# A change to a kernel

A Trainium2 kernel in raw Bass. Each change is traced through the code before it is run; then its result is given, and at the end why.

## The inputs

From the reference program:

~~~python
kernel_name = 'mk_dlrm_tower_d1_rec_r8_92a173'
~~~

The reference program's inputs, by name, type and shape:

~~~text
dense_ctx: float32 [1024, 16]
ids: int32 [1024, 39]
tbl_0: float32 [125000, 16]
tbl_1: float32 [125000, 16]
tbl_2: float32 [125000, 16]
tbl_3: float32 [1000, 16]
tbl_4: float32 [125000, 16]
tbl_5: float32 [1250, 16]
tbl_6: float32 [12500, 16]
tbl_7: float32 [12500, 16]
tbl_8: float32 [1000, 16]
tbl_9: float32 [125000, 16]
tbl_10: float32 [1250, 16]
tbl_11: float32 [1000, 16]
tbl_12: float32 [1000, 16]
tbl_13: float32 [1250, 16]
tbl_14: float32 [1250, 16]
tbl_15: float32 [1250, 16]
tbl_16: float32 [125000, 16]
tbl_17: float32 [12500, 16]
tbl_18: float32 [12500, 16]
tbl_19: float32 [125000, 16]
tbl_20: float32 [1250, 16]
tbl_21: float32 [12500, 16]
tbl_22: float32 [1250, 16]
tbl_23: float32 [1250, 16]
tbl_24: float32 [1250, 16]
tbl_25: float32 [1250, 16]
tbl_26: float32 [125000, 16]
tbl_27: float32 [12500, 16]
tbl_28: float32 [125000, 16]
tbl_29: float32 [1250, 16]
tbl_30: float32 [12500, 16]
tbl_31: float32 [125000, 16]
tbl_32: float32 [1250, 16]
tbl_33: float32 [1000, 16]
tbl_34: float32 [125000, 16]
tbl_35: float32 [125000, 16]
tbl_36: float32 [1250, 16]
tbl_37: float32 [1000, 16]
tbl_38: float32 [125000, 16]
W_top1: float32 [400, 512]
b_top1: float32 [512]
W_top2: float32 [512, 256]
b_top2: float32 [256]
W_top3: float32 [256, 1]
L0_rec_W0: float32 [128, 1521]
L0_rec_b0: float32 [128]
L0_rec_W1: float32 [128, 4992]
L0_rec_b1: float32 [128]
L0_rec_W2: float32 [128, 4992]
L0_rec_b2: float32 [128]
~~~

## The kernel

This version passes the check below. Lines that stand in the diff are not repeated here, as marked.

~~~python
from contextlib import ExitStack
import numpy as np
import concourse.bass as bass
from concourse import mybir
F32 = mybir.dt.float32
F32R = mybir.dt.float32r
I32 = mybir.dt.int32
U32 = mybir.dt.uint32
ALU = mybir.AluOpType
ACT = mybir.ActivationFunctionType
AX = mybir.AxisListType
P = 128
NF = 39
D = 16
H = 128
B = 1024
GROUP = 128
GROUPS = B // GROUP
BLOCK = 32
BLOCKS = GROUP // BLOCK
COLS = BLOCK * D
TILE = P // D
TILES = BLOCK // TILE
PAIRS = TILES // 2
CHUNKS = 10
STEPS = PAIRS * CHUNKS
SHIFTS = NF // 2 + 1
ROWS0 = 3 * NF
CHUNKS0 = -(-SHIFTS // 3)
NP2 = NF + 1
FIELDS = [range(4 * c, min(4 * c + 4, NF)) for c in range(CHUNKS)]
ACT_CHUNKS = (1, 3, 5, 7, 9)
TERMS = sum(len(FIELDS[c]) for c in ACT_CHUNKS)
DVE_UPTO, ACT_UPTO = [0], [0]
for c, f in enumerate(FIELDS):
# ... lines 36 to 47 stand in the diff
    return (2 * c + q) % PARTS
def rows0(c):
    return NF * len(shifts0(c))
def build(nc, t):
    ctx = ExitStack()
    with ctx:
        def sb(name, shape, dt=F32):
            return ctx.enter_context(nc.sbuf_tensor(name, shape, dt))
        def ps(name, shape):
            return ctx.enter_context(nc.psum_tensor(name, shape, F32))
        def sem(name):
            return ctx.enter_context(nc.semaphore(name))
# ... lines 60 to 67 stand in the diff
        bias1 = sb("bias1", [P, H])
        bias2 = sb("bias2", [P, 1])
        bias2_sum = sb("bias2_sum", [P, 1])
        wt1 = sb("wt1", [P, 3, 512])
        wt1_dense = sb("wt1_dense", [D, 512])
        wt2 = sb("wt2", [P, 4, 256])
        wt3 = sb("wt3", [P, 2])
        bt1 = sb("bt1", [P, 4])
        bt2 = sb("bt2", [P, 2])
        ids = sb("ids", [P, NF], I32)
        gathered = sb("gathered", [P, NF, D])
        e_rows = sb("e_rows", [P, D, ROWS0])
        x0 = sb("x0", [ROWS0, COLS])
# ... lines 81 to 91 stand in the diff
        z_top = sb("z_top", [P, 3, GROUP])
        dense = sb("dense", [D, GROUP])
        h1 = sb("h1", [P, 4, GROUP])
        h2 = sb("h2", [P, 2, GROUP])
        y = sb("y", [1, GROUP])
        parts = [ps(f"part{i}", [P, 512]) for i in range(PARTS)]
        ps_x1 = ps("ps_x1", [P, 512])
        ps_misc = ps("ps_misc", [P, 512])
        ps_top = ps("ps_top", [P, 512])
        s_w1 = sem("w1_loaded")
        s_w0 = sem("w0_loaded")
        s_const = sem("constants_loaded")
        s_top_w = sem("top_weights_loaded")
        s_ids = sem("ids_loaded")
        s_gathered = sem("tables_gathered")
# ... lines 107 to 112 stand in the diff
        s_turned = sem("x0_turned")
        s_x0 = sem("x0_ready")
        s_turned_t = sem("x0_t_turned")
        s_x0t = sem("x0_t_ready")
# ... lines 117 to 122 stand in the diff
        s_x1lo = sem("x1_lo_ready")
        s_z0 = sem("z0_ready")
        s_part = sem("part_full")
        s_acc = sem("vector_terms_added")
        s_term = sem("scalar_terms_ready")
        s_tree = sem("gpsimd_sums")
        s_folds = sem("vector_folds")
        s_x2 = sem("x2_ready")
        s_p2 = sem("pair_sums_done")
        s_p2out = sem("pair_sums_stored")
        s_ztop = sem("z_top_copies")
        s_z2 = sem("z2_done")
        s_z2out = sem("z2_stored")
        s_dense = sem("dense_loaded")
        s_h1 = sem("h1_done")
        s_h1out = sem("h1_stored")
        s_h2 = sem("h2_done")
        s_h2out = sem("h2_stored")
        s_y = sem("y_done")
        s_yout = sem("y_copied")
        s_stored = sem("y_written")
        s_met = sem("transposes_begun")
        s_begun = sem("gathers_begun")
        def some(count):
            return not isinstance(count, int) or count > 0
        def tile(q, n):
            return slice((2 * n + q) * P, (2 * n + q + 1) * P)
        block = ctx.enter_context(nc.Block())
        @block.sync
        def _(sp):
            sp.dma_start(ids[:], t["ids"][0:GROUP, :]).then_inc(s_ids, 16)
            sp.dma_start(ident[:], t["ident"]).then_inc(s_const, 16)
            sp.dma_start(own_row[:], t["own_row"]).then_inc(s_const, 16)
            sp.dma_start(bias0[:], t["b0"]).then_inc(s_const, 16)
# ... lines 157 to 164 stand in the diff
            sp.dma_start(wt2[:], t["wt2"]).then_inc(s_top_w, 16)
            sp.dma_start(wt3[:], t["wt3"]).then_inc(s_top_w, 16)
            sp.dma_start(bt1[:], t["bt1"]).then_inc(s_top_w, 16)
            sp.dma_start(bt2[:], t["bt2"]).then_inc(s_top_w, 16)
            def shift(m):
                sp.wait_ge(s_x0, m + 1)
                for c in range(CHUNKS0):
# ... lines 172 to 197 stand in the diff
        @block.gpsimd
        def _(pool):
            def gather(fields):
                for f in fields:
                    pool.indirect_dma_start(
                        out=gathered[:, f, :], out_offset=None, in_=t[f"tbl_{f}"],
                        in_offset=bass.IndirectOffsetOnAxis(ap=ids[:, f:f + 1].bitcast(U32), axis=0),
                    ).then_inc(s_gathered, 16)
            def spread(par, m):
                pool.wait_ge(s_x0t, m + 1)
                if some(TILES * (m - 1)):
                    pool.wait_ge(s_p2, TILES * (m - 1))
                for i in range(TILES):
                    ins = pool.tensor_tensor(
                        x0_blocks[par][:, i, 0:NF, :],
                        x0_t[par][:, i, :].unsqueeze(2).to_broadcast([P, NF, TILE]),
# ... lines 214 to 240 stand in the diff
            pool.wait_ge(s_const, 16 * 5)
            for par in range(2):
# ... lines 243 to 267 stand in the diff
                act.wait_ge(s_gathered, (g + 1) * NF * 16)
                if some(BLOCKS * g):
                    act.wait_ge(s_turned, BLOCKS * g)
                act.activation(e_rows[:].rearrange("p d (r j) -> p d r j", r=3),
                               gathered[:].rearrange("p j d -> p d j").unsqueeze(2).to_broadcast([P, D, 3, NF]),
                               ACT.Copy).then_inc(s_erows, 1)
            def store_x0(m):
                act.wait_ge(s_turned, m + 1)
                if some(CHUNKS0 * m):
# ... lines 277 to 282 stand in the diff
                               ACT.Copy).then_inc(s_x0t, 1)
            def store_x1(par, m):
                act.wait_ge(s_l0, CHUNKS0 * (m + 1))
                if some(m):
                    act.wait_ge(s_z0, m)
                act.activation(x1_hi[par][:], ps_x1[:], ACT.Identity, bias=bias0[:]).then_inc(s_x1hi, 1)
                act.activation(x1[:], ps_x1[:], ACT.Identity, bias=bias0[:]).then_inc(s_x1, 1)
            def store_pair_sums(i, col):
                act.wait_ge(s_p2, i + 1)
                act.activation(pair_sums[:, :, bass.ds(col, TILE)],
                               ps_misc[:, 0:NP2 * TILE].rearrange("p (j b) -> p j b", b=TILE),
                               ACT.Copy).then_inc(s_p2out, 1)
            def multiply(v, c, p, par):
                for q in range(2):
                    act.wait_ge(s_part, 2 * v + 1 + q)
                    for n, j in enumerate(FIELDS[c]):
                        act.activation(terms[p][q][:, ACT_UPTO[c] // 2 + n, :], parts[bank(c, q)][:, n * H:(n + 1) * H],
                                       ACT.Copy, scale=x0_t[par][:, 2 * p + q, j:j + 1]).then_inc(s_term, 1)
            def store_z1(g):
                act.wait_ge(s_p2out, (g + 1) * GROUP // TILE)
                act.activation(z_top[:, 1, :], pair_sums[:, NF, :], ACT.Copy).then_inc(s_ztop, 1)
            def store_z2(g):
                act.wait_ge(s_z2, g + 1)
                act.activation(z_top[:, 2, :], ps_top[:, 0:GROUP], ACT.Identity,
                               bias=bias2_sum[:]).then_inc(s_z2out, 1)
            def store_h1(g):
                act.wait_ge(s_h1, g + 1)
                for i in range(4):
                    act.activation(h1[:, i, :], ps_top[:, i * GROUP:(i + 1) * GROUP], ACT.Relu,
                                   bias=bt1[:, i:i + 1]).then_inc(s_h1out, 1)
            def store_h2(g):
                act.wait_ge(s_h2, g + 1)
                for i in range(2):
                    act.activation(h2[:, i, :], ps_top[:, i * GROUP:(i + 1) * GROUP], ACT.Relu,
                                   bias=bt2[:, i:i + 1]).then_inc(s_h2out, 1)
            def store_y(g):
                act.wait_ge(s_y, g + 1)
                if some(16 * g):
                    act.wait_ge(s_stored, 16 * g)
                act.activation(y[:], ps_top[0:1, 0:GROUP], ACT.Copy).then_inc(s_yout, 1)
            act.wait_ge(s_const, 16 * 5)
            act.mul(bias2_sum[:], bias2[:], float(D)).then_inc(s_b2, 1)
            act.wait_ge(s_b2, 1)
            act.wait_ge(s_w1, 16)
# ... lines 327 to 333 stand in the diff
                    n = BLOCKS * g + blk
                    more = not (last and blk == BLOCKS - 1)
                    for s in range(STEPS):
# ... lines 337 to 355 stand in the diff
                            act.wait_ge(s_z0, n + 1)
                            if not first:
                                act.wait_ge(s_h1, g)
                            act.activation(z_top[:, 0, :], z0[:], ACT.Copy).then_inc(s_ztop, 1)
                        if not first:
                            if blk == 0 and s == 18:
                                store_z2(g - 1)
                            if blk == 1 and s == TOP1_AT[-1] + 1:
                                store_h1(g - 1)
                            if blk == 2 and s == 11:
                                store_h2(g - 1)
                            if blk == 3 and s == 8:
                                store_y(g - 1)
            group(0, True, False)
            with act.Fori(1, GROUPS - 1) as g:
                group(g, False, False)
            group(GROUPS - 1, False, True)
            for q in range(2):
                store_pair_sums(B // TILE - 2 + q, GROUP - (2 - q) * TILE)
            store_z1(GROUPS - 1)
            store_z2(GROUPS - 1)
            store_h1(GROUPS - 1)
            store_h2(GROUPS - 1)
            store_y(GROUPS - 1)
        @block.vector
        def _(dve):
            def product(m, c):
                k = CHUNKS0 * m + c
# ... lines 384 to 395 stand in the diff
                dve.tensor_tensor(x1_lo[par][:], x1[:], x1_hi[par][:].bitcast(F32),
                                  ALU.subtract).then_inc(s_x1lo, 1)
# ... lines 398 to 407 stand in the diff
                    dve.wait_ge(s_acc, PER_PAIR * (u + 1) - 1 + q)
                    dve.tensor_tensor(x[:, 12:16, :], x[:, 12:16, :], x[:, 16:20, :], ALU.add).then_inc(s_folds, 1)
            def add_terms(u, c, p, par):
                k = PER_PAIR * u + DVE_UPTO[c]
                for n, j in enumerate(FIELDS[c]):
                    for q in range(2):
                        if n == 0:
                            dve.wait_ge(s_part, 2 * (CHUNKS * u + c) + 1 + q)
                        if c or n:
                            dve.wait_ge(s_acc, k + 2 * n + q - 1)
                        total = terms[p][q][:, TERMS, :]
                        dve.scalar_tensor_tensor(
                            out=total, in0=parts[bank(c, q)][:, n * H:(n + 1) * H],
# ... lines 421 to 431 stand in the diff
            dve.wait_ge(s_x0t, 1)
            def group(g, first, last):
                for blk in range(BLOCKS):
                    n = BLOCKS * g + blk
                    more = not (last and blk == BLOCKS - 1)
                    for s in range(STEPS):
                        p, c = divmod(s, CHUNKS)
                        if c not in ACT_CHUNKS:
# ... lines 440 to 452 stand in the diff
                                dve.wait_ge(s_ztop, 2 * g + 1)
                            sum_x1(n + 1, BLOCK * ((blk + 1) % BLOCKS))
            group(0, True, False)
            with dve.Fori(1, GROUPS - 1) as g:
                group(g, False, False)
            group(GROUPS - 1, False, True)
            fold_late(PAIRS * BLOCKS * GROUPS - 1, 1)
        @block.tensor
        def _(pe):
            def turn_x0(blk, m):
# ... lines 463 to 470 stand in the diff
                    ins = pe.transpose(ps_misc[0:ROWS0, d * BLOCK:(d + 1) * BLOCK], e_rows[r, d, :], ident[r, r])
# ... lines 472 to 489 stand in the diff
                f = slice(FIELDS[c][0], FIELDS[c][-1] + 1)
                for q in range(2):
                    q2 = 1 - q
                    back = (PARTS + 1 - 2 * q) // 2
                    c2, u2 = (c - back) % CHUNKS, u - (c < back)
                    if c2 in ACT_CHUNKS:
                        count = 2 * TERMS * u2 + ACT_UPTO[c2 + 1] - len(FIELDS[c2]) * (1 - q2)
                        if some(count):
                            pe.wait_ge(s_term, count)
                    else:
                        count = PER_PAIR * u2 + DVE_UPTO[c2 + 1] - 1 + q2
                        if some(count):
                            pe.wait_ge(s_acc, count)
                    out = parts[bank(c, q)][:, 0:w]
                    hi = x1_hi[par][:, tile(q, p)]
                    lo = x1_lo[par][:, tile(q, p)]
                    pe.matmul(out, hi, w1_hi[:, f, :], start=True, stop=False)
                    pe.matmul(out, hi, w1_lo[:, f, :], start=False, stop=False)
                    if c == 0 and p == 0 and q == 0:
                        pe.wait_ge(s_x1lo, u // PAIRS + 1 if isinstance(u, int) else block_count[0])
                    pe.matmul(out, lo, w1_hi[:, f, :], start=False, stop=True).then_inc(s_part, 1)
            def sum_pairs(i, par, k, p, q, m):
                pe.wait_ge(s_x2, i + 1)
                if some(i):
                    pe.wait_ge(s_p2out, i)
                pe.matmul(ps_misc[:, 0:NP2 * TILE], terms[p][q][:, 0, :],
                          x0_blocks[par][:, k, :, :].rearrange("p j b -> p (j b)"), start=True,
                          stop=True).then_inc(s_p2, 1)
            def z2(g, js):
                if js[0] == 0:
                    pe.wait_ge(s_p2out, (g + 1) * GROUP // TILE)
                    if some(g):
                        pe.wait_ge(s_yout, g)
                for j in js:
                    ins = pe.matmul(ps_top[:, 0:GROUP], w2[:, j, :], pair_sums[:, j, :], start=(j == 0),
                                    stop=(j == NF - 1))
                if js[-1] == NF - 1:
                    ins.then_inc(s_z2, 1)
            def top1(g, i, last):
                if i == 0:
                    pe.wait_ge(s_z2out, g + 1)
                    pe.wait_ge(s_ztop, 2 * g + 2)
                    pe.wait_ge(s_dense, 16 * (g + 1))
                out = ps_top[:, i * GROUP:(i + 1) * GROUP]
                for k in range(3):
                    pe.matmul(out, wt1[:, k, i * P:(i + 1) * P], z_top[:, k, :], start=(k == 0), stop=False)
                ins = pe.matmul(out, wt1_dense[:, i * P:(i + 1) * P], dense[:], start=False, stop=True)
                if i == 3:
                    ins.then_inc(s_h1, 1)
            def top2(g, i):
                if i == 0:
                    pe.wait_ge(s_h1out, 4 * (g + 1))
                for k in range(4):
                    ins = pe.matmul(ps_top[:, i * GROUP:(i + 1) * GROUP], wt2[:, k, i * P:(i + 1) * P],
                                    h1[:, k, :], start=(k == 0), stop=(k == 3))
                if i == 1:
                    ins.then_inc(s_h2, 1)
            def top3(g):
                pe.wait_ge(s_h2out, 2 * (g + 1))
                for k in range(2):
                    ins = pe.matmul(ps_top[0:1, 0:GROUP], wt3[:, k:k + 1], h2[:, k, :], start=(k == 0),
                                    stop=(k == 1))
                ins.then_inc(s_y, 1)
            erow_count = [1]
            block_count = [1]
# ... lines 555 to 563 stand in the diff
            Z2_STEP = 6
            def group(g, first, last):
                for blk in range(BLOCKS):
# ... lines 567 to 595 stand in the diff
                                top2(g - 1, (s - 5) // 2)
                            if blk == 3 and s == 5:
                                top3(g - 1)
                    if more:
                        pe.wait_ge(s_x1hi, n + 2)
            group(0, True, False)
            with pe.Fori(1, GROUPS - 1) as g:
                group(g, False, False)
            group(GROUPS - 1, False, True)
            g = GROUPS - 1
            for q in range(2):
                sum_pairs(B // TILE - 2 + q, 1, 2 + q, 1, q, 0)
            z2(g, range(NF))
            for i in range(4):
                top1(g, i, True)
            for i in range(2):
                top2(g, i)
            top3(g)
def kernel(**inputs):
    import concourse.bacc as bacc
    from concourse.bass_utils import run_bass_kernel_spmd as run
    x = {k: np.asarray(v) for k, v in inputs.items()}
    first = np.tile(np.arange(NF), 3 * CHUNKS0)
    shift = np.repeat(np.arange(3 * CHUNKS0), NF)
    second = (first + shift) % NF
    W0 = x["L0_rec_W0"].reshape(H, NF, NF)
    used = (shift < SHIFTS)[:, None]
    w0 = np.where(used, W0[:, first, second].T, np.float32(0))
    mirror = np.where(used & (shift > 0)[:, None], W0[:, second, first].T, np.float32(0))
    def chunks0(a):
        return a.reshape(CHUNKS0, ROWS0, H).transpose(1, 0, 2)
    arrays = {
        "ids": x["ids"],
        "dense": x["dense_ctx"].T,
        "ident": np.eye(P, dtype=np.float32),
        "own_row": np.repeat(np.eye(TILE, dtype=np.float32), D, axis=0),
        "w0": chunks0(w0),
        "w0_mirror": chunks0(mirror),
        "w1": x["L0_rec_W1"].reshape(H, NF, H).transpose(2, 1, 0),
        "w2": x["L0_rec_W2"].reshape(H, NF, H).transpose(2, 1, 0),
        "b0": x["L0_rec_b0"].reshape(H, 1),
        "b1": x["L0_rec_b1"].reshape(1, H),
        "b2": x["L0_rec_b2"].reshape(H, 1),
        "wt1": x["W_top1"][:3 * P].reshape(3, P, 512).transpose(1, 0, 2),
        "wt1_dense": x["W_top1"][3 * P:],
        "wt2": x["W_top2"].reshape(4, P, 256).transpose(1, 0, 2),
        "wt3": x["W_top3"].reshape(2, P).T,
        "bt1": x["b_top1"].reshape(4, P).T,
        "bt2": x["b_top2"].reshape(2, P).T,
    }
    arrays.update({f"tbl_{f}": x[f"tbl_{f}"] for f in range(NF)})
    nc = bacc.Bacc("TRN2", target_bir_lowering=False, num_devices=1)
    given, t = {}, {}
    for name, a in arrays.items():
        a = np.ascontiguousarray(a)
        given[f"in_{name}"] = a
        t[name] = nc.dram_tensor(f"in_{name}", a.shape, mybir.dt.from_np(a.dtype), kind="ExternalInput").ap()
    t["y"] = nc.dram_tensor("out_y", (1, B), F32, kind="ExternalOutput").ap()
    build(nc, t)
    r = run(nc, [given], core_ids=[0])
    return r.results[0]["out_y"].reshape(B, 1)
~~~

## The check

Each version is built for the chip and then run in the instruction-level simulator with its race detector on. The run must end, and the outputs must be finite and agree with the reference within bounds. A version can fail by a data race, a semaphore race, a deadlock, NaN or inf, wrong values, a read of memory that it has not written, or a refusal by the build. The simulator fills memory that was never written with NaN and refuses most reads of bytes that still belong to an earlier tile. The race detector takes semaphore waits and drains, with what follows from them, as order. Queue order serves between TensorE's matmuls and transposes, except in the row-tile case below; on another engine it does not order a compute instruction's write after an earlier compute instruction's read, whatever the distance. It also counts as data races, when nothing orders them, two engines on one PSUM bank and 32-partition quadrant, reads included; two matmuls from different row tiles of one tiling mode into one bank and quadrant; and two Pool instructions in which different Q7 cores both read or both write the same 16 partitions, the cores being counted from each operand's start partition. A wait on an engine's compute instruction covers its earlier compute instructions. Most reads of SBUF or PSUM bytes last written under another tensor's name are refused, padding included.

## Change 1, to the kernel above

~~~diff
--- before.py
+++ after.py
@@ -36,12 +36,14 @@
     DVE_UPTO.append(DVE_UPTO[-1] + 2 * len(f) * (c not in ACT_CHUNKS))
     ACT_UPTO.append(ACT_UPTO[-1] + 2 * len(f) * (c in ACT_CHUNKS))
 PER_PAIR = DVE_UPTO[-1]
-PRODUCTS_AT = {2: [0], 6: [1, 2], 8: [3, 4], 12: [5, 6]}
-LAYER0_AT = {5: [0], 8: [1], 9: [2], 11: [3], 12: [4], 15: [5], 16: [6]}
-PROD_BUFS = 3
+PRODUCT_AT = {0: 0, 2: 1, 4: 2, 6: 3, 8: 4, 10: 5, 12: 6}
+HIGH_AT = {1: 0, 3: 1, 5: 2, 7: 3, 9: 4, 11: 5, 13: 6}
+LOW_AT = {2: 0, 4: 1, 6: 2, 8: 3, 10: 4, 12: 5, 14: 6}
+LAYER0_AT = {5: 0, 7: 1, 9: 2, 11: 3, 13: 4, 15: 5, 16: 6}
 TOP1_AT = [2, 4, 6, 13]
 PARTS = 5
-GATHERS = 8
+EARLY = [range(0, 5), range(5, 10)]
+REST = [range(i, min(i + 6, NF)) for i in range(10, NF, 6)]
 def shifts0(c):
     return range(3 * c, min(3 * c + 3, SHIFTS))
 def bank(c, q):
@@ -60,8 +62,8 @@
         w1_hi = sb("w1_hi", [P, NF, H], F32R)
         w1_lo = sb("w1_lo", [P, NF, H], F32R)
         w2 = sb("w2", [P, NF, H])
-        w0 = sb("w0", [ROWS0, CHUNKS0, H])
-        w0_mirror = sb("w0_mirror", [ROWS0, CHUNKS0, H])
+        w0_hi = sb("w0_hi", [ROWS0, CHUNKS0, H], F32R)
+        w0_lo = sb("w0_lo", [ROWS0, CHUNKS0, H], F32R)
         ident = sb("ident", [P, P])
         own_row = sb("own_row", [P, TILE])
         bias0 = sb("bias0", [P, 1])
@@ -81,11 +83,14 @@
         x0_shifted = sb("x0_shifted", [ROWS0, CHUNKS0, COLS])
         x0_t = [sb(f"x0_t{i}", [P, TILES, NF]) for i in range(2)]
         x0_blocks = [sb(f"x0_blocks{i}", [P, TILES, NP2, TILE]) for i in range(2)]
-        prods = [sb(f"prods{i}", [ROWS0, COLS]) for i in range(PROD_BUFS)]
+        prods = [sb(f"prods{i}", [ROWS0, COLS]) for i in range(2)]
+        prods_hi = [sb(f"prods_hi{i}", [ROWS0, COLS], F32R) for i in range(2)]
+        prods_lo = [sb(f"prods_lo{i}", [ROWS0, COLS], F32R) for i in range(2)]
         x1 = sb("x1", [P, COLS])
         x1_hi = [sb(f"x1_hi{i}", [P, COLS], F32R) for i in range(2)]
         x1_lo = [sb(f"x1_lo{i}", [P, COLS], F32R) for i in range(2)]
         terms = [[sb(f"terms{i}{q}", [P, TERMS + 1, H]) for q in range(2)] for i in range(2)]
+        w0_raw, w0_mirror = (x[0:ROWS0, 0:CHUNKS0, :] for x in terms[0])
         pair_sums = sb("pair_sums", [P, NP2, GROUP])
         w1_raw = pair_sums
         z0 = sb("z0", [P, GROUP])
@@ -107,6 +112,8 @@
         s_w1hi = sem("w1_hi_ready")
         s_w1lo = sem("w1_lo_ready")
         s_w0sum = sem("w0_folded")
+        s_w0hi = sem("w0_hi_ready")
+        s_w0lo = sem("w0_lo_ready")
         s_b2 = sem("bias2_sum_ready")
         s_ones = sem("own_row_columns_ready")
         s_erows = sem("e_rows_ready")
@@ -117,6 +124,8 @@
         s_blocks = sem("x0_blocks_ready")
         s_shifted = [sem(f"x0_shifted{c}_loaded") for c in range(CHUNKS0)]
         s_prods = sem("products_ready")
+        s_high = sem("products_hi_ready")
+        s_low = sem("products_lo_ready")
         s_l0 = sem("layer0_matmuls")
         s_x1 = sem("x1_ready")
         s_x1hi = sem("x1_hi_ready")
@@ -157,8 +166,8 @@
             sp.dma_start(bias1[:], t["b1"].to_broadcast([P, H])).then_inc(s_const, 16)
             sp.dma_start(bias2[:], t["b2"]).then_inc(s_const, 16)
             sp.dma_start(w1_raw[:, 0:NF, :], t["w1"]).then_inc(s_w1, 16)
-            sp.dma_start(w0[:], t["w0"]).then_inc(s_w0, 16)
-            sp.dma_start(w0_mirror[:], t["w0_mirror"]).then_inc(s_w0, 16)
+            sp.dma_start(w0_raw, t["w0"]).then_inc(s_w0, 16)
+            sp.dma_start(w0_mirror, t["w0_mirror"]).then_inc(s_w0, 16)
             sp.dma_start(w2[:], t["w2"]).then_inc(s_top_w, 16)
             sp.dma_start(wt1[:], t["wt1"]).then_inc(s_top_w, 16)
             sp.dma_start(wt1_dense[:], t["wt1_dense"]).then_inc(s_top_w, 16)
@@ -172,26 +181,33 @@
                     for i, s in enumerate(shifts0(c)):
                         sp.dma_start(x0_shifted[i * NF:(i + 1) * NF, c, :],
                                      x0[s:s + NF, :]).then_inc(s_shifted[c], 16)
-            def group(g, first, last):
+            def group(g, first, last, before_last):
                 n = BLOCKS * g
-                if not last:
-                    sp.wait_ge(s_gathered, (g + 1) * NF * 16)
-                    sp.dma_start(ids[:], t["ids"][bass.ds((g + 1) * GROUP, GROUP), :]).then_inc(s_ids, 16)
-                for blk in range(BLOCKS - 1):
-                    shift(n + blk + 1)
+                shift(n + 2)
+                shift(n + 3)
+                if not (last or before_last):
+                    shift(n + 4)
+                    sp.wait_ge(s_gathered, (g + 2) * NF * 16)
+                    sp.dma_start(ids[:], t["ids"][bass.ds((g + 2) * GROUP, GROUP), :]).then_inc(s_ids, 16)
+                elif before_last:
+                    shift(n + 4)
                 if not first:
                     sp.wait_ge(s_h1, g)
                 sp.dma_start(dense[:], t["dense"][:, bass.ds(g * GROUP, GROUP)]).then_inc(s_dense, 16)
                 if not last:
-                    shift(n + BLOCKS)
+                    shift(n + 5)
                 if not first:
                     sp.wait_ge(s_yout, g)
                     sp.dma_start(t["y"][:, bass.ds((g - 1) * GROUP, GROUP)], y[:]).then_inc(s_stored, 16)
+            sp.wait_ge(s_gathered, NF * 16)
+            sp.dma_start(ids[:], t["ids"][GROUP:2 * GROUP, :]).then_inc(s_ids, 16)
             shift(0)
-            group(0, True, False)
-            with sp.Fori(1, GROUPS - 1) as g:
-                group(g, False, False)
-            group(GROUPS - 1, False, True)
+            shift(1)
+            group(0, True, False, False)
+            with sp.Fori(1, GROUPS - 2) as g:
+                group(g, False, False, False)
+            group(GROUPS - 2, False, False, True)
+            group(GROUPS - 1, False, True, False)
             sp.wait_ge(s_yout, GROUPS)
             sp.dma_start(t["y"][:, B - GROUP:B], y[:]).then_inc(s_stored, 16)
             sp.wait_ge(s_stored, 16 * GROUPS)
@@ -214,27 +230,30 @@
                         own_row[:].unsqueeze(1).to_broadcast([P, NF, TILE]), ALU.mult)
                 ins.then_inc(s_blocks, 1)
             def sums_early(u, i):
-                k = 10 * u
+                k = 12 * u
                 for q, x in enumerate(terms[i]):
-                    pool.wait_ge(s_folds, 4 * u + 1 + q)
+                    pool.wait_ge(s_term, 2 * TERMS * u + ACT_UPTO[4] - 4 * (1 - q))
+                    pool.tensor_tensor(x[:, 0:4, :], x[:, 0:4, :], x[:, 4:8, :], ALU.add).then_inc(s_tree, 1)
+                for q, x in enumerate(terms[i]):
+                    pool.wait_ge(s_tree, k + 1 + q)
                     pool.wait_ge(s_term, 2 * TERMS * u + ACT_UPTO[6] - 4 * (1 - q))
                     pool.tensor_tensor(x[:, 0:4, :], x[:, 0:4, :], x[:, 8:12, :], ALU.add).then_inc(s_tree, 1)
                 for q, x in enumerate(terms[i]):
-                    pool.wait_ge(s_tree, k + 1 + q)
+                    pool.wait_ge(s_tree, k + 3 + q)
                     pool.tensor_tensor(x[:, 0:2, :], x[:, 0:2, :], x[:, 2:4, :], ALU.add).then_inc(s_tree, 1)
                 for q, x in enumerate(terms[i]):
-                    pool.wait_ge(s_tree, k + 3 + q)
+                    pool.wait_ge(s_tree, k + 5 + q)
                     pool.tensor_tensor(x[:, 0, :], x[:, 0, :], x[:, 1, :], ALU.add).then_inc(s_tree, 1)
             def sums_late(u, i):
-                k = 10 * u
+                k = 12 * u + 8
                 for q, x in enumerate(terms[i]):
-                    pool.wait_ge(s_folds, 4 * u + 3 + q)
+                    pool.wait_ge(s_folds, 2 * u + 1 + q)
                     pool.tensor_tensor(x[:, 12:14, :], x[:, 12:14, :], x[:, 14:16, :], ALU.add).then_inc(s_tree, 1)
                 for q, x in enumerate(terms[i]):
-                    pool.wait_ge(s_tree, k + 7 + q)
+                    pool.wait_ge(s_tree, k + 1 + q)
                     pool.tensor_tensor(x[:, 12, :], x[:, 12, :], x[:, 13, :], ALU.add).then_inc(s_tree, 1)
                 for q, x in enumerate(terms[i]):
-                    pool.wait_ge(s_tree, k + 9 + q)
+                    pool.wait_ge(s_tree, k + 3 + q)
                     pool.tensor_tensor(x[:, 0, :], x[:, 0, :], x[:, 12, :], ALU.add).then_inc(s_x2, 1)
             pool.wait_ge(s_ids, 16)
             gather(range(NF))
@@ -243,25 +262,34 @@
                 for i in range(TILES):
                     pool.tensor_copy(x0_blocks[par][:, i, NF, :], own_row[:]).then_inc(s_ones, 1)
             spread(0, 0)
-            def group(g, last):
+            def gather_first(g):
+                pool.wait_ge(s_ids, 16 * (g + 1))
+                pool.wait_ge(s_erows, g)
+                pool.sem_inc(s_begun, 1)
+                gather(EARLY[0])
+            gather_first(1)
+            gather(EARLY[1])
+            def group(g, last, before_last):
                 for blk in range(BLOCKS):
                     n = BLOCKS * g + blk
                     for p in range(PAIRS):
                         i = PAIRS * blk + p
-                        if not last and i * GATHERS < NF:
-                            if i == 0:
-                                pool.wait_ge(s_ids, 16 * (g + 2))
-                                pool.wait_ge(s_erows, g + 1)
-                                pool.sem_inc(s_begun, 1)
-                            gather(range(i * GATHERS, min(NF, (i + 1) * GATHERS)))
+                        if not last and i < len(REST):
+                            gather(REST[i])
+                        if not last and not before_last and blk == BLOCKS - 1:
+                            if p == 0:
+                                gather_first(g + 2)
+                            else:
+                                gather(EARLY[p])
                         sums_early(PAIRS * n + p, p)
                         sums_late(PAIRS * n + p, p)
                         if p == 0 and not (last and blk == BLOCKS - 1):
                             spread((blk + 1) % 2, n + 1)
-            group(0, False)
-            with pool.Fori(1, GROUPS - 1) as g:
-                group(g, False)
-            group(GROUPS - 1, True)
+            group(0, False, False)
+            with pool.Fori(1, GROUPS - 2) as g:
+                group(g, False, False)
+            group(GROUPS - 2, False, True)
+            group(GROUPS - 1, True, False)
         @block.scalar
         def _(act):
             def erows(g):
@@ -277,6 +305,15 @@
                     act.wait_ge(s_prods, CHUNKS0 * m)
                 src = ps_misc[0:ROWS0, :].rearrange("p (d b) -> p b d", d=D)
                 act.activation(x0[:].rearrange("p (b d) -> p b d", d=D), src, ACT.Copy).then_inc(s_x0, 1)
+            def high(m, c):
+                k = CHUNKS0 * m + c
+                act.wait_ge(s_prods, k + 1)
+                if c >= 2:
+                    act.wait_ge(s_l0, k - 1)
+                elif some(m):
+                    act.wait_ge(s_l0, CHUNKS0 * m)
+                r = rows0(c)
+                act.activation(prods_hi[c % 2][0:r, :], prods[c % 2][0:r, :], ACT.Copy).then_inc(s_high, 1)
             def store_x0t(par, m):
                 act.wait_ge(s_turned_t, m + 1)
                 act.activation(x0_t[par][:].rearrange("p i j -> p (i j)"), ps_misc[:, 0:TILES * NF],
@@ -327,7 +364,12 @@
             act.activation(w1_hi[:], w1_raw[:, 0:NF, :], ACT.Copy).then_inc(s_w1hi, 1)
             erows(0)
             store_x0(0)
+            act.wait_ge(s_w0sum, 1)
+            act.activation(w0_hi[:], w0_raw, ACT.Copy).then_inc(s_w0hi, 1)
             store_x0t(0, 0)
+            for c in range(CHUNKS0):
+                high(0, c)
+            store_x0(1)
             store_x1(0, 0)
             def group(g, first, last):
                 for blk in range(BLOCKS):
@@ -337,19 +379,21 @@
                         p, c = divmod(s, CHUNKS)
                         if c in ACT_CHUNKS:
                             multiply(STEPS * n + s, c, p, blk % 2)
-                        if s == 0 and more:
-                            store_x0(n + 1)
-                        if s in (7, 8) and not (first and blk == 0):
-                            col = (BLOCK * blk - BLOCK + (s - 5) * TILE) % GROUP
-                            store_pair_sums(TILES * n - 9 + s, col)
+                        if s in HIGH_AT and more:
+                            high(n + 1, HIGH_AT[s])
+                        if s == 15 and not (last and blk >= BLOCKS - 2):
+                            store_x0(n + 2)
+                        if s in (9, 10) and not (first and blk == 0):
+                            col = (BLOCK * blk - BLOCK + (s - 7) * TILE) % GROUP
+                            store_pair_sums(TILES * n - 11 + s, col)
                         if s == 4 and more:
                             store_x0t((blk + 1) % 2, n + 1)
-                        if s == 8 and blk == 0 and not first:
+                        if s == 10 and blk == 0 and not first:
                             store_z1(g - 1)
                         if s == 16 and more:
                             store_x1((blk + 1) % 2, n + 1)
-                        if s in (17, 18):
-                            store_pair_sums(TILES * n + s - 17, BLOCK * blk + (s - 17) * TILE)
+                        if s in (18, 19):
+                            store_pair_sums(TILES * n + s - 18, BLOCK * blk + (s - 18) * TILE)
                         if s == 14 and blk == 2 and not last:
                             erows(g + 1)
                         if s == 6 and blk == 3:
@@ -384,12 +428,18 @@
                 dve.wait_ge(s_shifted[c], 16 * len(shifts0(c)) * (m + 1))
                 if c == 0:
                     dve.wait_ge(s_x0, m + 1)
-                if c >= PROD_BUFS:
-                    dve.wait_ge(s_l0, k + 1 - PROD_BUFS)
+                r = rows0(c)
+                if c >= 2:
+                    dve.wait_ge(s_low, k - 1)
                 elif some(m):
-                    dve.wait_ge(s_l0, CHUNKS0 * m)
+                    dve.wait_ge(s_low, CHUNKS0 * m)
+                dve.tensor_tensor(prods[c % 2][0:r, :], x0_shifted[0:r, c, :], x0[0:r, :], ALU.mult).then_inc(s_prods, 1)
+            def low(m, c):
+                dve.wait_ge(s_high, CHUNKS0 * m + c + 1)
+                dve.wait_ge(s_prods, CHUNKS0 * m + c + 1)
                 r = rows0(c)
-                dve.tensor_tensor(prods[c % PROD_BUFS][0:r, :], x0_shifted[0:r, c, :], x0[0:r, :], ALU.mult).then_inc(s_prods, 1)
+                dve.tensor_tensor(prods_lo[c % 2][0:r, :], prods[c % 2][0:r, :], prods_hi[c % 2][0:r, :].bitcast(F32),
+                                  ALU.subtract).then_inc(s_low, 1)
             def split_x1(par, m):
                 dve.wait_ge(s_x1, m + 1)
                 dve.wait_ge(s_x1hi, m + 1)
@@ -398,10 +448,6 @@
             def sum_x1(m, col):
                 dve.tensor_reduce(z0[:, bass.ds(col, BLOCK)], x1[:].rearrange("p (b d) -> p b d", d=D),
                                   AX.X, ALU.add).then_inc(s_z0, 1)
-            def fold_early(u, p):
-                for q, x in enumerate(terms[p]):
-                    dve.wait_ge(s_term, 2 * TERMS * u + ACT_UPTO[4] - 4 * (1 - q))
-                    dve.tensor_tensor(x[:, 0:4, :], x[:, 0:4, :], x[:, 4:8, :], ALU.add).then_inc(s_folds, 1)
             def fold_late(u, p):
                 for q, x in enumerate(terms[p]):
                     dve.wait_ge(s_term, 2 * TERMS * (u + 1) - 3 * (1 - q))
@@ -421,11 +467,16 @@
                             scalar=x0_t[par][:, 2 * p + q, j:j + 1], in1=total if c or n else bias1[:],
                             op0=ALU.mult, op1=ALU.add).then_inc(s_acc, 1)
             dve.wait_ge(s_w0, 32)
-            dve.tensor_tensor(w0[:], w0[:], w0_mirror[:], ALU.add).then_inc(s_w0sum, 1)
+            dve.tensor_tensor(w0_raw, w0_raw, w0_mirror, ALU.add).then_inc(s_w0sum, 1)
             dve.wait_ge(s_w1hi, 1)
             dve.tensor_tensor(w1_lo[:], w1_raw[:, 0:NF, :], w1_hi[:].bitcast(F32), ALU.subtract).then_inc(s_w1lo, 1)
+            dve.wait_ge(s_w0hi, 1)
+            dve.tensor_tensor(w0_lo[:], w0_raw, w0_hi[:].bitcast(F32), ALU.subtract).then_inc(s_w0lo, 1)
+            product(0, 0)
             for c in range(CHUNKS0):
-                product(0, c)
+                if c + 1 < CHUNKS0:
+                    product(0, c + 1)
+                low(0, c)
             split_x1(0, 0)
             sum_x1(0, 0)
             dve.wait_ge(s_const, 16 * 5)
@@ -440,13 +491,13 @@
                             add_terms(PAIRS * n + p, c, p, blk % 2)
                         if c == 0 and not (first and blk == 0 and s == 0):
                             fold_late(PAIRS * n + p - 1, 1 - p)
-                        if c == 4:
-                            fold_early(PAIRS * n + p, p)
                         if not more:
                             continue
-                        for c0 in PRODUCTS_AT.get(s, ()):
-                            product(n + 1, c0)
-                        if s == 17:
+                        if s in PRODUCT_AT:
+                            product(n + 1, PRODUCT_AT[s])
+                        if s in LOW_AT:
+                            low(n + 1, LOW_AT[s])
+                        if s == 16:
                             split_x1((blk + 1) % 2, n + 1)
                         if s == 18:
                             if blk == BLOCKS - 1:
@@ -463,8 +514,8 @@
                 pe.wait_ge(s_erows, m // BLOCKS + 1 if isinstance(m, int) else erow_count[0])
                 if some(m):
                     pe.wait_ge(s_x0t, m)
-                if some(TILES * (m - 1) - 2):
-                    pe.wait_ge(s_p2out, TILES * (m - 1) - 2)
+                if some(TILES * (m - 2)):
+                    pe.wait_ge(s_p2out, TILES * (m - 2))
                 pe.sem_inc(s_met, 1)
                 r = slice(BLOCK * blk, BLOCK * (blk + 1))
                 for d in range(D):
@@ -472,18 +523,22 @@
                 ins.then_inc(s_turned, 1)
             def turn_x0t(m):
                 pe.wait_ge(s_x0, m + 1)
+                if some(TILES * (m - 1) - 2):
+                    pe.wait_ge(s_p2out, TILES * (m - 1) - 2)
                 pe.sem_inc(s_met, 1)
                 for i in range(TILES):
                     ins = pe.transpose(ps_misc[:, i * NF:(i + 1) * NF], x0[0:NF, i * P:(i + 1) * P],
                                        ident[0:NF, 0:NF])
                 ins.then_inc(s_turned_t, 1)
             def layer0(m, c):
-                pe.wait_ge(s_prods, CHUNKS0 * m + c + 1)
-                if c == 0:
-                    if some(m):
-                        pe.wait_ge(s_x1, m)
+                if c == 0 and some(m):
+                    pe.wait_ge(s_x1, m)
                 r = rows0(c)
-                pe.matmul(ps_x1[:], w0[0:r, c, :], prods[c % PROD_BUFS][0:r, :], start=(c == 0),
+                pe.wait_ge(s_high, CHUNKS0 * m + c + 1)
+                pe.matmul(ps_x1[:], w0_hi[0:r, c, :], prods_hi[c % 2][0:r, :], start=(c == 0), stop=False)
+                pe.matmul(ps_x1[:], w0_lo[0:r, c, :], prods_hi[c % 2][0:r, :], start=False, stop=False)
+                pe.wait_ge(s_low, CHUNKS0 * m + c + 1)
+                pe.matmul(ps_x1[:], w0_hi[0:r, c, :], prods_lo[c % 2][0:r, :], start=False,
                           stop=(c == CHUNKS0 - 1)).then_inc(s_l0, 1)
             def layer1(u, c, p, par):
                 w = len(FIELDS[c]) * H
@@ -555,9 +610,11 @@
             pe.wait_ge(s_const, 16 * 5)
             turn_x0(0, 0)
             turn_x0t(0)
+            pe.wait_ge(s_w0lo, 1)
             pe.wait_ge(s_w0sum, 1)
             for c in range(CHUNKS0):
                 layer0(0, c)
+            turn_x0(1, 1)
             pe.wait_ge(s_x1hi, 1)
             pe.wait_ge(s_w1lo, 1)
             pe.wait_ge(s_top_w, 16 * 7)
@@ -567,29 +624,30 @@
                     n = BLOCKS * g + blk
                     more = not (last and blk == BLOCKS - 1)
                     par, nxt = blk % 2, (blk + 1) % 2
-                    erow_count[0] = g + 1 + (blk + 1) // BLOCKS
+                    erow_count[0] = g + 1 + (blk + 2) // BLOCKS
                     block_count[0] = n + 1
                     for s in range(STEPS):
                         p, c = divmod(s, CHUNKS)
                         layer1(PAIRS * n + p, c, p, par)
-                        if s == 0 and more:
-                            turn_x0((blk + 1) % BLOCKS, n + 1)
-                        if more:
-                            for c0 in LAYER0_AT.get(s, ()):
-                                layer0(n + 1, c0)
-                        if s in (7, 8) and not (first and blk == 0):
-                            if s == 7 and more:
+                        if s == 15 and not (last and blk >= BLOCKS - 2):
+                            turn_x0((blk + 2) % BLOCKS, n + 2)
+                        if s in LAYER0_AT and more:
+                            layer0(n + 1, LAYER0_AT[s])
+                        if s in (9, 10) and not (first and blk == 0):
+                            if s == 9 and more:
                                 pe.wait_ge(s_x0t, n + 2)
-                            sum_pairs(TILES * n - 9 + s, nxt, s - 5, 1, s - 7, n - 1)
+                            sum_pairs(TILES * n - 11 + s, nxt, s - 7, 1, s - 9, n - 1)
                         if s == 3 and more:
                             turn_x0t(n + 1)
-                        if s in (17, 18):
-                            if s == 17:
+                        if s in (18, 19):
+                            if s == 18:
                                 pe.wait_ge(s_blocks, n + 1)
-                            sum_pairs(TILES * n + s - 17, par, s - 17, 0, s - 17, n)
+                                if not (last and blk >= BLOCKS - 2):
+                                    pe.wait_ge(s_x0, n + 3)
+                            sum_pairs(TILES * n + s - 18, par, s - 18, 0, s - 18, n)
                         if not first:
-                            if blk == 0 and 10 <= s < 17:
-                                z2(g - 1, range((s - 10) * Z2_STEP, min(NF, (s - 9) * Z2_STEP)))
+                            if blk == 0 and 11 <= s < 18:
+                                z2(g - 1, range((s - 11) * Z2_STEP, min(NF, (s - 10) * Z2_STEP)))
                             if blk == 1 and s in TOP1_AT:
                                 top1(g - 1, TOP1_AT.index(s), last)
                             if blk == 2 and s in (5, 7):
~~~

### Trace

**Step 1. Hunks in order.**
- Constants: `PRODUCT_AT`, `HIGH_AT`, `LOW_AT`, `LAYER0_AT` give one chunk per step; gathers become `EARLY`/`REST`.
- Buffers: `w0_hi`/`w0_lo` (F32R) replace `w0`/`w0_mirror`; raw weights become views of `terms[0]`; `prods`, `prods_hi`, `prods_lo` get two each.
- New semaphores: `s_w0hi`, `s_w0lo`, `s_high`, `s_low`.
- SP: weight DMAs into `terms[0]`; `shift` runs two blocks ahead, ids two groups ahead.
- Pool: the first fold moves in from VectorE (12 `s_tree` per pair); gathers re-split.
- ACT: `high`, w0 rounding, `store_x0(n + 2)` at s=15, pair stores at 9, 10, 18, 19.
- DVE: `low`, new `product` waits, `fold_early` removed, `split_x1` at 16.
- PE: three matmuls per `layer0`, `turn_x0(n + 2)` at 15, `sum_pairs` at 9, 10, 18, 19, `z2` at 11–17.

**Step 2. Space.** In bytes per partition: `w1_hi`, `w1_lo`, `w2` 59904; `w0_hi`, `w0_lo` 7168; `terms` 40960; `pair_sums` 20480; `x0_shifted` 14336; six product buffers 12288; `wt1`, `wt1_dense`, `wt2` 12288; `x0_blocks` 10240; `x1` with hi and lo 10240; `e_rows` 7488; `gathered` 2496; `x0` 2048; `x0_t` 1248; `z0`, `z_top`, `dense`, `h1`, `h2`, `y` 6144; small ones near 1256. The sum is 208584, plus perhaps 200 of padding. The Trainium skill's SBUF page gives about 208 KiB, 212992. It fits by roughly 4 KiB.

**Step 3. Do weights inside `terms[0]` clash with terms?** The views cover slots 0–6 of 20 and rows 0–116; the DMAs fill exactly those under the same tensor name. DVE sums in place, ACT reads after `s_w0sum`, DVE subtracts after `s_w0hi`. ACT's first `multiply` into slots 0–3 waits `s_part`, and PE passed `pe.wait_ge(s_w0lo, 1)` before any `layer1`. DVE's early write goes to slot `TERMS` = 19. No overlap is left unordered.

**Step 4. Product pipeline.** With k = 7m + c:
- `product(c)` overwrites `prods[c % 2]` after `s_low >= k - 1`, hence after `low(c-2)`, which itself waited for `high(c-2)`: both readers are finished.
- `high(c)` overwrites `prods_hi` after `s_l0 >= k - 1`, so `layer0(c-2)` is done; `low(c-2)` is done through `s_prods`.
- `low(c)` overwrites `prods_lo` after `s_high`, inheriting that `s_l0` wait.
- For c = 0, 1 the waits are 7m on `s_low` and `s_l0`.

Chunk 6 has shifts 18 and 19, 78 rows, and all readers use `rows0(c)`. F32R outputs come from ACT copies and DVE subtracts, and both matmul operands are F32R. Operands start at partition 0.

**Step 5. Can this pipeline deadlock?** In the prologue DVE runs product 0, product 1, low 0, product 2 (needs low 0), low 1, and so on; ACT `high(2)` needs `layer0(0)`, which needs `low(0)`. In a middle block: ACT s=5 `high(2)` needs PE s=5 `layer0(0)`, which needs DVE s=2 `low(0)`, which needs ACT s=1. At the end, DVE s=14 `low(6)` needs ACT s=13 `high(6)`, which needs PE s=13 `layer0(4)`, which needs DVE s=10 `low(4)`. PE s=16 `layer0(6)` needs DVE s=14, and ACT and DVE then take x1 at s=16. Every dependency goes to an earlier step, or to the same step on an engine ahead.

**Step 6. `ps_misc`.** For block n:
- s=3, `turn_x0t(n+1)`: waits `s_p2out` 4n-2, and pair 4n-3 was stored at the previous s=19; `s_x0 >= n + 2` covers the earlier turn.
- s=9: waits `s_x0t` n+2, then pair 4n-2 waits `s_p2out` 4n-2.
- s=15, `turn_x0(n+2)`: `s_x0t` n+2 and `s_p2out` 4n, reached at ACT s=10.
- s=18: `s_x0` n+3, so `store_x0(n+2)` has read the bank.

In the last group, blocks 2 and 3 make no `turn_x0`, and at s=18 the `s_p2out` wait suffices. The prologue `turn_x0(1, 1)` waits `s_x0t` 1; block 0's s=3 waits `s_x0` 2. The bank is never shared unordered. The row-tile hazard between successive `turn_x0` calls (partitions 32·blk) is closed by the `s_x0t` wait, which follows the earlier turn's whole chain.

**Step 7. Overwriting `x0` early.** `store_x0(n+2)` waits `s_prods` 7(n+2), so all products of n+1 are done, each having waited its `s_shifted`; the shift DMAs are thus finished. `turn_x0t(n+1)` precedes the `s_turned` increment on PE. `x0_shifted` is reused only after `s_x0`, which inherits the same product wait.

**Step 8. `e_rows` and gathers.** `erows(g+1)` at block 2, s=14 waits `s_turned` 4(g+1); the last of those turns ran at block 1, s=15. PE at block 2, s=15 needs `erow_count` = g + 1 + 4//4 = g+2, right. `REST` starts at 10, 16, 22, 28, 34: five parts, the last at pair 4, block 2, p=0, before `erows` needs it. ids for g+2 load after `s_gathered` (g+2)·624, and `gather_first(g+2)` waits `s_ids` 16(g+3) and `s_erows` g+2. With the first two loads the counts are 16, 32, then 48 in group 0. In group 6 the `REST` fields of group 7 are fetched, and its early ones in group 5. All counts meet.

**Step 9. SP loop.** Shifts: 0, 1, then per group n+2, n+3, n+4, n+5; group 6 does 26–29, group 7 does 30, 31. The `s_h1` g wait before `shift(n+5)` is met at block 1 and `shift(n+5)` is needed only in block n+4. No cycle.

**Step 10. Does removing `fold_early` leave a hole?** Its `s_term` wait moves to Pool: chunks 1 and 3 give ACT_UPTO[4] = 16, with q=0 needing 12. Tree counts per pair are 2+2+2+2, then 2+2, so 12, and `sums_late` starts at 12u+8. `s_folds` is now 2 per pair, matched by `2 * u + 1 + q`. ACT's next write into `terms[0]` (block n+1, s=1) follows pair stores at s=18, 19, whose `s_p2` implies `s_x2` and all Pool reads. For `terms[1]` the stores at s=9, 10 precede s=11. DVE's rewrite of slot 19 is preceded by `s_acc` waits past `fold_late`.

**Step 11. `pair_sums` and z2.** Columns at s=9: 32·blk - 32 + 16 (mod 128), tile 2, right. `z2` at s=11 waits 16·g stores, complete at s=10; its seven steps cover 39 fields and end at s=17. ACT's s=18 store waits `s_p2`, issued by PE after `z2`. `store_z2` at s=18 waits PE s=17.

**Step 12. x1.** `store_x1` waits `s_l0` 7(n+2) and `s_z0`; `layer0(m, 0)` waits `s_x1` m before restarting `ps_x1`. One group stays open there with a single `start`, and other matmuls use other banks, as the PSUM page's `first_mm` rule requires.

**Step 13. Forecast.** No fault was found. The riskiest new access is ACT's `store_x0(n + 2)`, overwriting `x0` while n+1 is current; `act.wait_ge(s_prods, CHUNKS0 * m)` closes it. Residual doubt lies in the narrow SBUF margin and the cross-block chains. The version should pass.

Verdict before the run: it passes the check (chance of passing: 85 in 100).

### Result

The version passed the check.

## Why change 1 passed

A near version failed with a data race:

~~~text
RaceCondition: Single-core race (core 0)
WRITE(prods0) without proper synchronization with prior op READ(prods0) which is DVE instruction #6, but this WRITE is only synchronized with DVE instructions through #4.
Prior Instruction I-4515 : DVE TensorTensor wait:S[products_ready]>=1 out=[dt.float32r@prods_lo0_set:[[512, 117], [1, 512]]] in=[dt.float32@prods0_set:[[512, 117], [1, 512]], dt.float32@prods_hi0_set:[[512, 117], [1, 512]]] op=AluOpType.subtract  update:S[products_lo_ready]++1
[cut]
~~~

From that version to this one:

~~~diff
--- before.py
+++ after.py
@@ -430,4 +430,8 @@
                     dve.wait_ge(s_x0, m + 1)
                 r = rows0(c)
+                if c >= 2:
+                    dve.wait_ge(s_low, k - 1)
+                elif some(m):
+                    dve.wait_ge(s_low, CHUNKS0 * m)
                 dve.tensor_tensor(prods[c % 2][0:r, :], x0_shifted[0:r, c, :], x0[0:r, :], ALU.mult).then_inc(s_prods, 1)
             def low(m, c):
~~~

The weakest place is `prods[c % 2]`. A product buffer now has two readers, ACT's `high` and DVE's `low`, and `product` refills it two chunks later on the queue that also issues `low`. By the check's rule, queue order on an engine other than TensorE does not order a compute instruction's write after an earlier compute instruction's read.

The lines that keep it right are `dve.wait_ge(s_low, k - 1)` for `c >= 2` and `dve.wait_ge(s_low, CHUNKS0 * m)` for c of 0 and 1 in every block after the first. `s_low` at k - 1 means that `low(c-2)` has finished. That `low` itself waited `s_high`, so ACT's read is covered too.

The near version differs only by lacking those waits. Its message names the prior read, the subtract from `prods0` into `prods_lo0`, as DVE #6. In queue order DVE issues the w0 sum, `w1_lo`, `w0_lo`, `product(0, 0)`, `product(0, 1)`, `low(0, 0)`, so #6 is `low(0, 0)`. The write is likely `product(0, 2)`, next on the queue. It was synchronized only through #4, `product(0, 0)`, whose `s_prods` increment the read had waited for. With the line, k = 2 and the wait is `s_low >= 1`. In the kernel before the change the reader was the layer-0 matmul, and an `s_l0` wait protected the buffer.

On a chip. No chip run of this version is shown, and a pass in the simulator leaves that open.

The trace in hindsight. The forecast was right. Step 4 decided it: it follows `prods[c % 2]` to `s_low >= k - 1`, sees that this finishes `low(c-2)`, and draws ACT's read in through `high(c-2)`. That is the pair whose wait the near version lacked. Recounted: the SBUF sum is 208584 bytes, roughly 4 KiB below about 208 KiB; `s_tree` advances 12 per pair; `ACT_UPTO[4]` is 16; `REST` has five parts. The pass settles the doubts of step 13: the narrow space margin and, for the simulator only, the cross-block chains. Step 13 ranks `store_x0` as riskiest, while the run shown bears on `product`. No step rested on left-out lines; the 200 bytes of padding in step 2 were a guess, small against the margin.

To carry over. When a change gives a rotated buffer a new reader on the same VectorE queue that refills it, check that a wait or an explicit drain orders the refill after that reader's previous use of the buffer, as the wait on `s_low` does here, and that the readers on other engines are covered too.
